# A change to a kernel

A Trainium2 kernel in Tile. Each change is traced through the code before it is run; then its result is given, and at the end why.

## The kernel

This version passes the check below.

~~~python
from collections import deque
from contextlib import ExitStack
import concourse.bass as bass
import concourse.tile as tile
from concourse import bass_isa, mybir
from concourse._compat import with_exitstack
F32 = mybir.dt.float32
I32 = mybir.dt.int32
U8 = mybir.dt.uint8
U16 = mybir.dt.uint16
AF = mybir.ActivationFunctionType
ALU = mybir.AluOpType
AX = mybir.AxisListType
PSUM = bass.MemoryType.PSUM
DRAM = bass.MemoryType.DRAM
P = 128
D = 256
H = 128
LA = 2
CH = 512
ALPHA = 0.01
BETA = 1.0 - ALPHA
LN_EPS = 1e-5
COS_EPS = 1e-4
TINY = 1e-37
MAGIC = 1597463007.0
@with_exitstack
def gnn_stack(ctx: ExitStack, tc: tile.TileContext, a: dict, N: int, out: bass.AP):
    nc = tc.nc
    NT = (N + P - 1) // P
    NP = NT * P
    NB = (NP + CH - 1) // CH
    LASTP = N - (NT - 1) * P
    assert LASTP == P - 1
    def bw(b):
        return min(CH, NP - b * CH)
    def tiles_of(b):
        return range(4 * b, min(4 * b + 4, NT))
    const = ctx.enter_context(tc.tile_pool(name="const", bufs=1))
    big = ctx.enter_context(tc.tile_pool(name="big", bufs=1))
    wts = ctx.enter_context(tc.tile_pool(name="wts", bufs=1))
    cols = ctx.enter_context(tc.tile_pool(name="cols", bufs=2))
    mpool = ctx.enter_context(tc.tile_pool(name="mpool", bufs=2))
    work = ctx.enter_context(tc.tile_pool(name="work", bufs=2))
    dram = ctx.enter_context(tc.tile_pool(name="dram", bufs=1, space=DRAM))
    ps_o = ctx.enter_context(tc.tile_pool(name="ps_o", bufs=5, space=PSUM))
    ps_b = ctx.enter_context(tc.tile_pool(name="ps_b", bufs=3, space=PSUM))
    def bank(name):
        return ps_b.tile([P, CH], F32, tag="pb", name=name)
    engines = mybir.EngineType
    start = tc.manual_schedule(
        engines={engines.PE, engines.Activation, engines.DVE, engines.Pool}
    )
    start.__enter__()
    ones = const.tile([P, P], F32, name="ones")
    nc.vector.memset(ones, 1.0)
    turned = bank("turned")
    for _ in range(8):
        nc.tensor.matmul(turned[:, :P], ones, ones, start=True, stop=True)
    count = const.tile([P, P], F32, name="count")
    nc.vector.memset(count[:, 0:1], 1.0)
    n = 1
    while n < P:
        nc.vector.tensor_scalar(
            count[:, n : 2 * n], count[:, :n], float(n), None, ALU.add
        )
        n *= 2
    part = const.tile([P, P], F32, name="part")
    nc.vector.memset(part, 1.0 / (4 * P))
    for k in range(4):
        nc.tensor.matmul(turned[:, :P], count, part, start=(k == 0), stop=(k == 3))
    ident = const.tile([P, P], F32, name="ident")
    nc.vector.tensor_tensor(ident, turned[:, :P], count, ALU.is_equal)
    ispad = ident[:, P - 1 : P]
    notpad = const.tile([P, 1], F32, name="notpad")
    nc.vector.tensor_scalar(notpad, ispad, -1.0, 1.0, ALU.mult, ALU.add)
    V = [
        [big.tile([P, D + 1], F32, name=f"v{i}_{t}") for t in range(NT)]
        for i in range(2)
    ]
    FT = [big.tile([P, 2, CH], F32, name=f"ft{g}") for g in range(NB)]
    mask_d = [dram.tile([P, NT * bw(b)], U8, name=f"mask_d{b}") for b in range(NB)]
    s_d = [dram.tile([1, bw(b)], F32, name=f"s_d{b}") for b in range(NB)]
    a_d = {k: dram.tile([1, 4 * P], F32, name=f"a_d{k}") for k in ("1", "3a", "3b", "3c")}
    x_d = {
        k: [dram.tile([P, D], F32, name=f"x{k}_d{t}") for t in range(NT)]
        for k in ("2", "3c")
    }
    def load(name, shape, src, pool=wts, tag=None):
        t = pool.tile(shape, F32, tag=tag or name, name=name)
        nc.sync.dma_start(t, src)
        return t
    def load_w(name, pool=wts, tag=None):
        src = a[name].rearrange("(h p) n -> p h n", p=P)
        return load("w_" + name, [P, 2, a[name].shape[1]], src, pool, tag)
    w = {}
    def rsqrt(dst, v, n):
        g = cols.tile([P, n], I32, tag="rs_g", name="rs_g")
        nc.vector.tensor_scalar(g, v.bitcast(I32), -0.5, MAGIC, ALU.mult, ALU.add)
        y = g.bitcast(F32)
        vh = cols.tile([P, n], F32, tag="rs_v", name="rs_v")
        nc.vector.tensor_scalar(vh, v, -0.5, None, ALU.mult)
        for k in range(3):
            q = cols.tile([P, n], F32, tag="rs_q", name="rs_q")
            nc.vector.tensor_tensor(q, y, y, ALU.mult)
            nc.vector.tensor_tensor(q, q, vh, ALU.mult)
            z = dst if k == 2 else cols.tile([P, n], F32, tag="rs_y", name="rs_y")
            nc.vector.scalar_tensor_tensor(z, q, 1.5, y, ALU.add, ALU.mult)
            y = z
    def times(wt, v):
        pr = bank("pr")
        for f in range(2):
            for h in range(2):
                nc.tensor.matmul(
                    pr[:, 2 * f : 2 * f + 2],
                    wt[:, h, f * P : (f + 1) * P],
                    v[:, 2 * h : 2 * h + 2],
                    start=(h == 0),
                    stop=(h == 1),
                )
        return pr[:, :4]
    def gat_rows(key, wt, v):
        c = wts.tile([P, 4], F32, tag="wa", name="wa")
        nc.scalar.copy(
            c.rearrange("p (i f) -> p f i", i=2),
            times(wt, v).rearrange("p (f i) -> p f i", i=2),
        )
        yield
        pr = bank("prt")
        nc.tensor.transpose(pr[:4, :P], c, ident)
        rt = wts.tile([4, P], F32, tag="rt", name="rt")
        nc.scalar.copy(rt, pr[:4, :P])
        nc.sync.dma_start(a_d[key].rearrange("o (c n) -> (o c) n", n=P), rt)
        r = wts.tile([P, 2, D], F32, tag="row_" + key, name="row_" + key)
        nc.sync.dma_start(
            r.rearrange("p i n -> p (i n)"),
            a_d[key].rearrange("o n -> (o n)").partition_broadcast(P),
        )
        w["row_" + key] = r
    def load_a(key):
        return load("a_" + key, [P, 4], a["a_" + key])
    def setup1():
        w["1"] = load_w("l1_w")
        wt = load_w("l1_wt", wts, "scratch0")
        v = load_a("1")
        yield
        yield from gat_rows("1", wt, v)
    def setup2():
        wq = load_w("l2_wq", wts, "scratch1")
        wk = load_w("l2_wk", wts, "scratch2")
        bq = load("bq", [P, 2], a["l2_bq"])
        w["v"] = load_w("l2_wvt")
        bv = wts.tile([P, D], F32, tag="bv", name="bv")
        nc.sync.dma_start(bv, a["l2_bv"].partition_broadcast(P))
        w["bv"] = bv
        yield
        pg = bank("pg")
        for f in range(2):
            for h in range(2):
                nc.tensor.matmul(
                    pg[:, f * D : (f + 1) * D],
                    wq[:, h, f * P : (f + 1) * P],
                    wk[:, h, :],
                    start=(h == 0),
                    stop=(h == 1),
                )
        G = wts.tile([P, 2, D], F32, tag="G", name="G")
        nc.scalar.copy(G.rearrange("p s d -> p (s d)"), pg)
        yield
        pu = bank("pu")
        for f in range(2):
            for h in range(2):
                nc.tensor.matmul(
                    pu[:, f : f + 1],
                    wk[:, h, f * P : (f + 1) * P],
                    bq[:, h : h + 1],
                    start=(h == 0),
                    stop=(h == 1),
                )
        u = wts.tile([P, 2], F32, tag="u", name="u")
        nc.scalar.copy(u, pu[:, :2])
        w["G"], w["u"] = G, u
    def setup3a():
        w0t = load_w("l3_w0t", wts, "scratch1")
        w1 = load_w("l3_w1", wts, "scratch2")
        w1t = load_w("l3_w1t", wts, "scratch0")
        v = load_a("3a")
        yield
        pw = bank("pw")
        for f in range(2):
            for h in range(2):
                nc.tensor.matmul(
                    pw[:, f * D : (f + 1) * D],
                    w0t[:, h, f * P : (f + 1) * P],
                    w1[:, h, :],
                    start=(h == 0),
                    stop=(h == 1),
                )
        w01 = wts.tile([P, 2, D], F32, tag="w01", name="w01")
        nc.scalar.copy(w01.rearrange("p s d -> p (s d)"), pw)
        w["3a"] = w01
        yield
        c = wts.tile([P, 4], F32, tag="w1a", name="w1a")
        nc.scalar.copy(c, times(w1t, v))
        yield
        yield from gat_rows("3a", w0t, c)
    def setup3(key, n):
        w[key] = load_w(f"l3_w{n}")
        wt = load_w(f"l3_w{n}t", wts, "scratch1")
        v = load_a(key)
        yield
        yield from gat_rows(key, wt, v)
    def setups():
        for g in (setup1(), setup2(), setup3a(), setup3("3b", 2), setup3("3c", 3)):
            yield from g
            yield
    xTs = {}
    def load_xT(g):
        wd = bw(g)
        xT = work.tile([P, 2, CH], F32, tag="x4k", name="xT", bufs=2)
        src = a["xT"].rearrange("(h p) n -> p h n", p=P)
        if g == 0:
            for q, c in ((nc.scalar, 0), (nc.sync, D)):
                q.dma_start(xT[:, :, c : c + D], src[:, :, c : c + D])
        else:
            nc.sync.dma_start(xT[:, :, :wd], src[:, :, g * CH : g * CH + wd])
        xTs[g] = xT
    def load_x(g):
        for t in tiles_of(g):
            nc.sync.dma_start(V[0][t][:, :D], a["x"][t * P : (t + 1) * P, :])
    def prep0(g):
        wd = bw(g)
        xT = xTs[g]
        ts_ = tiles_of(g)
        ss = cols.tile([P, 2, 4], F32, tag="ss", name="ss")
        if len(ts_) < 4:
            nc.vector.memset(ss, 1.0)
        qks = []
        def squares(k):
            for i in range(2):
                s = qks[k][:, i * H : (i + 1) * H]
                c = ss[:, i, k : k + 1]
                jk = work.tile([P, H], F32, tag=f"sq{i}", name=f"sq{i}", bufs=1)
                if g < 2 and i == 1:
                    nc.vector.tensor_tensor_reduce(
                        jk, s, s, 1.0, 0.0, ALU.mult, ALU.add, c
                    )
                else:
                    nc.scalar.activation(jk, s, AF.Square, accum_out=c)
        for k, t in enumerate(ts_):
            pm = bank("pqk")
            for h in range(2):
                nc.tensor.matmul(
                    pm[:, : 2 * H],
                    xT[:, h, k * P : (k + 1) * P],
                    w["qk"][:, h, :],
                    start=(h == 0),
                    stop=(h == 1),
                )
            tag, bufs = ("y", 6) if g % 2 else ("qk", 4)
            qk = work.tile([P, 2 * H], F32, tag=tag, name="qk", bufs=bufs)
            if g in (1, 2):
                nc.scalar.copy(qk, pm[:, : 2 * H])
            else:
                nc.vector.tensor_copy(qk, pm[:, : 2 * H])
            qks.append(qk)
            if g == 0:
                squares(k)
        yield
        if g > 0:
            for k in range(len(ts_)):
                squares(k)
            yield
        sf = ss.rearrange("p i k -> p (i k)")
        nc.vector.tensor_scalar(sf, sf, COS_EPS * COS_EPS, None, ALU.max)
        rn = cols.tile([P, 8], F32, tag="rn", name="rn")
        rsqrt(rn, sf, 8)
        if g == 1:
            yield
        for k in range(len(ts_)):
            for i in (1, 0):
                s = qks[k][:, i * H : (i + 1) * H]
                c = rn[:, 4 * i + k : 4 * i + k + 1]
                if i == 0:
                    nc.scalar.mul(s, s, c)
                else:
                    nc.vector.tensor_scalar(s, s, c, None, ALU.mult)
        yield
        for i in (1, 0):
            pt = bank("pqkT")
            for k, t in enumerate(ts_):
                s = qks[k][:, i * H : (i + 1) * H]
                nc.tensor.transpose(pt[:, k * P : (k + 1) * P], s, ident)
            if i == 1 and g == 0:
                nc.vector.tensor_copy(FT[g][:, i, :wd], pt[:, :wd])
            else:
                nc.scalar.copy(FT[g][:, i, :wd], pt[:, :wd])
    masks = {}
    def new_mask(b):
        return mpool.tile([P, NT * CH], U8, tag="mask", name="mask")
    def mask(b, j, n=1):
        wd = bw(b)
        return masks[b][:, j * wd : (j + n) * wd]
    def fetch_mask(b):
        m = new_mask(b)
        nc.sync.dma_start(m[:, : NT * bw(b)], mask_d[b])
        return m
    adj_sum = {}
    stages = {}
    adj_order = deque((b, j) for b in range(NB) for j in range(0, NT, 2))
    def load_adj():
        if not adj_order:
            return
        b, j = adj_order.popleft()
        wd = bw(b)
        st = work.tile([P, 2 * CH], I32, tag="stage", name="stage", bufs=3)
        src = a["adj_a"][b] if wd == CH else a["adj_z"]
        nc.sync.dma_start(st[:, : 2 * wd], src[:, j * wd : (j + 2) * wd])
        stages[b, j] = st
    def take_adj(b, j):
        wd = bw(b)
        st = stages.pop((b, j))[:, : 2 * wd]
        nc.vector.tensor_scalar(mask(b, j, 2), st, 0, None, ALU.is_gt)
        if j == 0:
            adj_sum[b] = st
        elif j == 2:
            acc = work.tile([P, 2 * CH], I32, tag="acc", name="acc", bufs=1)
            acc = acc[:, : 2 * wd]
            nc.vector.tensor_tensor(acc, adj_sum[b], st, ALU.add)
            adj_sum[b] = acc
        else:
            acc = adj_sum[b]
            nc.vector.tensor_tensor(acc, acc, st, ALU.add)
    anyadj = {}
    def sum_adj(b):
        wd = bw(b)
        acc = adj_sum.pop(b)
        af = work.tile([P, CH], F32, tag="e", name="af", bufs=5)
        nc.vector.tensor_tensor(
            af[:, :wd], acc[:, :wd], acc[:, wd : 2 * wd], ALU.add
        )
        n = len(tiles_of(b))
        pa = bank("pasum")
        for k in range(n):
            nc.tensor.transpose(
                pa[:, k * P : (k + 1) * P], af[:, k * P : (k + 1) * P], ident
            )
        am = cols.tile([P, 4], F32, tag="am0", name="am0")
        nc.vector.tensor_reduce(
            am[:, :n], pa[:, :wd].rearrange("p (k q) -> p k q", q=P), AX.X, ALU.add
        )
        nc.vector.tensor_scalar(am[:, :n], am[:, :n], 0.0, 0.5, ALU.is_gt, ALU.mult)
        anyadj[b] = am
    def masked(b, j, t_):
        wd = bw(b)
        e = work.tile([P, CH], F32, tag="e", name="e", bufs=5)
        nc.vector.scalar_tensor_tensor(
            e[:, :wd], t_[:, :wd], 0.0, mask(b, j), ALU.add, ALU.mult
        )
        return e
    def weights0(b, j):
        wd = bw(b)
        if j % 2 == 0:
            take_adj(b, j)
            load_adj()
        ps = bank("ps")
        nc.tensor.matmul(
            ps[:, :wd],
            FT[j // 4][:, 0, (j % 4) * P : (j % 4 + 1) * P],
            FT[b][:, 1, :wd],
            start=True,
            stop=True,
        )
        t_ = work.tile([P, CH], F32, tag="a", name="ex", bufs=3)
        nc.scalar.activation(t_[:, :wd], ps[:, :wd], AF.Exp)
        return masked(b, j, t_)
    gq = {}
    def block2(b):
        wd = bw(b)
        g = work.tile([P, 2, CH], F32, tag="x4k", name="gT", bufs=2)
        for o in range(2):
            pm = bank("pgq")
            for h in range(2):
                nc.tensor.matmul(
                    pm[:, :wd],
                    w["G"][:, h, o * P : (o + 1) * P],
                    FT[b][:, h, :wd],
                    start=(h == 0),
                    stop=(h == 1),
                )
            nc.scalar.activation(
                g[:, o, :wd], pm[:, :wd], AF.Identity, bias=w["u"][:, o : o + 1]
            )
            yield
        gm = cols.tile([P, 2], F32, tag="gm", name="gm")
        nc.vector.tensor_reduce(
            gm, g[:, :, :wd], AX.X, ALU.max, apply_absolute_value=True
        )
        nc.vector.tensor_tensor(gm, gm, gm, ALU.mult)
        g1 = cols.tile([P, 1], F32, tag="g1", name="g1")
        nc.vector.tensor_tensor(g1, gm[:, 0:1], gm[:, 1:2], ALU.add)
        yield
        pn = bank("pn")
        nc.tensor.matmul(pn[:, :1], ones, g1, start=True, stop=True)
        yield
        n2 = cols.tile([P, 1], F32, tag="n2", name="n2")
        nc.vector.tensor_scalar(n2, pn[:, :1], TINY, None, ALU.max)
        off = cols.tile([P, 1], F32, tag="off", name="off")
        rsqrt(off, n2, 1)
        nc.vector.tensor_tensor(off, off, n2, ALU.mult)
        nc.vector.tensor_scalar(off, off, -1.0, 80.0, ALU.mult, ALU.add)
        nc.vector.tensor_scalar(off, off, 0.0, None, ALU.min)
        gq[b] = g, off
    def weights2(b, j):
        wd = bw(b)
        g, off = gq[b]
        ps = bank("ps")
        for h in range(2):
            nc.tensor.matmul(
                ps[:, :wd],
                FT[j // 4][:, h, (j % 4) * P : (j % 4 + 1) * P],
                g[:, h, :wd],
                start=(h == 0),
                stop=(h == 1),
            )
        t_ = work.tile([P, CH], F32, tag="a", name="ex", bufs=3)
        nc.scalar.activation(
            t_[:, :wd], ps[:, :wd], AF.Exp, bias=off, scale=1.0 / D**0.5
        )
        return masked(b, j, t_)
    class Gat:
        def __init__(self, key):
            self.row = w["row_" + key]
            self.sd = cols.tile([P, 2, NT], F32, tag="sd", name="sd")
            self.th = cols.tile([P, NT], F32, tag="th", name="th")
            self.rh = cols.tile([P, NT], F32, tag="rh", name="rh")
            self.nrh = cols.tile([P, NT], F32, tag="nrh", name="nrh")
            self.u = {}
        def scores(self, t, x):
            for i in range(2):
                jk = work.tile([P, D], F32, tag="ejunk", name="ejunk", bufs=2)
                nc.vector.tensor_tensor_reduce(
                    jk,
                    x,
                    self.row[:, i, :],
                    1.0,
                    0.0,
                    ALU.mult,
                    ALU.add,
                    self.sd[:, i, t : t + 1],
                )
        def shift(self, n):
            mx = cols.tile([P, 2], F32, tag="mx", name="mx")
            nc.vector.tensor_reduce(mx, self.sd[:, :, :n], AX.X, ALU.max)
            am = cols.tile([P, 2], F32, tag="am", name="am")
            nc.gpsimd.partition_all_reduce(am, mx, P, bass_isa.ReduceOp.max)
            self.nd = cols.tile([P, 1], F32, tag="nd", name="nd")
            self.nc = cols.tile([P, 1], F32, tag="ncs", name="ncs")
            self.ub = cols.tile([P, 1], F32, tag="ub", name="ub")
            nc.vector.tensor_scalar(self.nd, am[:, 1:2], -BETA, None, ALU.mult)
            nc.vector.tensor_tensor(self.nc, am[:, 0:1], am[:, 1:2], ALU.add)
            nc.vector.tensor_scalar(
                self.nc, self.nc, -BETA, 60.0, ALU.mult, ALU.add
            )
            nc.vector.tensor_scalar(self.nc, self.nc, 0.0, None, ALU.min)
            nc.vector.tensor_tensor(self.ub, self.nc, self.nd, ALU.subtract)
        def keys(self, lo, hi):
            d = self.sd[:, 1, lo:hi]
            nc.scalar.activation(self.th[:, lo:hi], d, AF.Exp, bias=self.nd)
            nc.scalar.activation(
                self.rh[:, lo:hi], d, AF.Exp, bias=self.nc, scale=ALPHA
            )
            nc.vector.tensor_scalar(
                self.nrh[:, lo:hi], self.rh[:, lo:hi], -1.0, None, ALU.mult
            )
        def rows(self, b):
            n = len(tiles_of(b))
            pr = bank("psr")
            nc.tensor.transpose(pr[:n, :P], self.sd[:, 0, 4 * b : 4 * b + n], ident)
            r = cols.tile([4, P], F32, tag="srow", name="srow")
            nc.scalar.copy(r[:n], pr[:n, :P])
            nc.sync.dma_start(s_d[b].rearrange("o (k p) -> (o k) p", p=P), r[:n])
        def block(self, b):
            wd = bw(b)
            u = work.tile([P, CH], F32, tag="u", name="u", bufs=2)
            nc.sync.dma_start(
                u[:, :wd], s_d[b].rearrange("o n -> (o n)").partition_broadcast(P)
            )
            for _ in range(6):
                yield
            nc.scalar.activation(
                u[:, :wd], u[:, :wd], AF.Exp, bias=self.ub, scale=BETA
            )
            self.u[b] = u
        def weights(self, b, j):
            wd = bw(b)
            t_ = work.tile([P, CH], F32, tag="a", name="re", bufs=3)
            nc.scalar.activation(
                t_[:, :wd],
                self.u[b][:, :wd],
                AF.Relu,
                bias=self.nrh[:, j : j + 1],
                scale=self.th[:, j : j + 1],
            )
            e = work.tile([P, CH], F32, tag="e", name="e", bufs=5)
            nc.vector.scalar_tensor_tensor(
                e[:, :wd],
                t_[:, :wd],
                self.rh[:, j : j + 1],
                mask(b, j),
                ALU.add,
                ALU.mult,
            )
            return e
    def turn(x4, n, out):
        half = "p k (n t) -> p t k n"
        pl = work.tile([P, 4, 2, D], U16, tag="x4k", name="planes", bufs=2)
        for t in range(2):
            nc.scalar.copy(pl[:, :n, t, :], x4[:, :n, :].bitcast(U16).rearrange(half, t=2)[:, t])
        yield
        tr = work.tile([P, 16, P], U16, tag="stage", name="turned", bufs=3)
        nc.sync.dma_start_transpose(
            out=tr[:, : 4 * n, :], in_=pl[:, :n].rearrange("p k t n -> p (k t n)")
        )
        for _ in range(3):
            yield
        trv = tr[:, : 4 * n, :].rearrange("p (k t h) i -> p t k h i", t=2, h=2)
        for t in range(2):
            nc.vector.tensor_copy(out(t), trv[:, t])
        yield
    class Sum:
        def __init__(self):
            self.acc = cols.tile([P, D], F32, tag="xsum", name="xsum")
            nc.gpsimd.memset(self.acc, 0.0)
        def add(self, t, x):
            r = LASTP if t == NT - 1 else P
            nc.vector.tensor_tensor(self.acc[:r], self.acc[:r], x[:r], ALU.add)
        def close(self, v):
            pm = bank("pmean")
            nc.tensor.matmul(pm[:, :D], ones, self.acc, start=True, stop=True)
            row = work.tile([P, D], F32, tag="mrow", name="mrow", bufs=1)
            nc.scalar.mul(row, pm[:, :D], 1.0 / N)
            nc.sync.dma_start(v[P - 1 : P, :D], row[P - 1 : P, :])
    def finish(L, b, pos):
        cur, nxt = V[L.i % 2], V[(L.i + 1) % 2]
        ts_ = list(tiles_of(b))
        n = len(ts_)
        wd = bw(b)
        st = cols.tile([P, 4, 2], F32, tag="st", name="st")
        ys = []
        def stats(k):
            bn = cols.tile([P, nc.vector.BN_STATS_DIM], F32, tag="bn", name="bn")
            nc.vector.bn_stats(bn, ys[k])
            nc.vector.bn_aggr(st[:, k, :], bn)
        def follow(ks, vals):
            for k in ks:
                L.sum.add(ts_[k], vals[k])
                if L.gat_next is not None:
                    L.gat_next.scores(ts_[k], vals[k])
        if L.key == "0":
            am = anyadj.pop(b)[:, :n]
            z_ = cols.tile([P, 4], F32, tag="zc", name="zc")
            for k in range(n):
                nc.vector.tensor_scalar(
                    z_[:, k : k + 1], pos[k][:, D : D + 1], TINY, None, ALU.max
                )
            c1 = cols.tile([P, 4], F32, tag="c1", name="c1")
            nc.vector.reciprocal(c1[:, :n], z_[:, :n])
            nc.vector.tensor_tensor(c1[:, :n], c1[:, :n], am, ALU.mult)
            for k in range(n):
                y = work.tile([P, D], F32, tag="y", name="y", bufs=6)
                nc.scalar.mul(y, pos[k][:, :D], c1[:, k : k + 1])
                ys.append(y)
            yield
            z0 = cols.tile([P, 4], F32, tag="z0", name="z0")
            nc.vector.tensor_scalar(z0[:, :n], z_[:, :n], 0.1, None, ALU.is_lt)
            if b == NB - 1:
                nc.vector.tensor_tensor(
                    z0[:, n - 1 : n], z0[:, n - 1 : n], notpad, ALU.mult
                )
            c2 = cols.tile([P, 4], F32, tag="c2", name="c2")
            nc.vector.tensor_scalar(c2[:, :n], am, -1.0, 2.0, ALU.mult, ALU.add)
            for k, t in enumerate(ts_):
                nc.vector.scalar_tensor_tensor(
                    ys[k], cur[t][:, :D], c2[:, k : k + 1], ys[k], ALU.mult, ALU.add
                )
                if k % 2:
                    yield
            pl = bank("plone")
            nc.tensor.transpose(pl[:n, :P], z0[:, :n], ident)
            lone = cols.tile([4, P], U8, tag="lone", name="lone")
            nc.scalar.copy(lone[:n], pl[:n, :P])
            nc.sync.dma_start(mask_d[b], masks[b][:, : NT * wd])
            nc.sync.dma_start(
                mask_d[b][P - 1 : P, (NT - 1) * wd :].rearrange(
                    "o (k p) -> (o k) p", p=P
                ),
                lone[:n],
            )
            for k in range(n):
                stats(k)
                if k % 2:
                    yield
        else:
            p4 = work.tile([P, 4, D], F32, tag="stage", name="p4", bufs=3)
            for k, t in enumerate(ts_):
                ri = cols.tile([P, 1], F32, tag="ri", name="ri", bufs=4)
                nc.vector.tensor_scalar(
                    ri, pos[k][:, D : D + 1], TINY, None, ALU.max
                )
                nc.vector.reciprocal(ri, ri)
                nc.scalar.mul(p4[:, k, :], pos[k][:, :D], ri)
            if L.key in x_d:
                x4 = work.tile([P, 4, D], F32, tag="stage", name="x4", bufs=3)
                xr = [x4[:, k, :] for k in range(4)]
                for k, t in enumerate(ts_):
                    nc.sync.dma_start(xr[k], x_d[L.key][t])
            else:
                xr = [cur[t][:, :D] for t in ts_]
            yield
            es, pTs = {}, {}
            final = L.key == "3c" and b == NB - 1
            if L.key != "2" and not final:
                pT4 = work.tile([P, 4, 2, P], F32, tag="x4k", name="pT4", bufs=2)
                yield from turn(
                    p4,
                    n,
                    lambda t: pT4[:, :n].bitcast(U16).rearrange(
                        "p k h (i t) -> p t k h i", t=2
                    )[:, t],
                )
                pTs = {k: pT4[:, k] for k in range(n)}
            def turned(k):
                pt = bank("ppT")
                for h in range(2):
                    nc.tensor.transpose(
                        pt[:, h * P : (h + 1) * P], p4[:, k, h * P : (h + 1) * P], ident
                    )
                pT = work.tile([P, 2, P], F32, tag="y", name="pT", bufs=6)
                nc.vector.tensor_copy(pT.rearrange("p h n -> p (h n)"), pt[:, :D])
                pTs[k] = pT
            def projected(k):
                if L.key == "2":
                    src = p4[:, k, :]
                else:
                    pm = bank("pproj")
                    pT = pTs.pop(k)
                    for h in range(2):
                        nc.tensor.matmul(
                            pm[:, :D],
                            pT[:, h, :],
                            w[L.w][:, h, :],
                            start=(h == 0),
                            stop=(h == 1),
                        )
                    src = pm[:, :D]
                e = work.tile([P, D], F32, tag="elu_e", name="elu_e", bufs=2)
                nc.vector.tensor_scalar(e, src, 0.0, None, ALU.min)
                nc.scalar.activation(e, e, AF.Exp)
                if L.hidden:
                    y = work.tile([P, D], F32, tag="y", name="z", bufs=6)
                    nc.vector.tensor_scalar(y, src, 0.0, None, ALU.max)
                else:
                    y = work.tile([P, D], F32, tag="y", name="y", bufs=6)
                    nc.vector.scalar_tensor_tensor(
                        y, src, 0.0, xr[k], ALU.max, ALU.add
                    )
                es[k] = e
                ys.append(y)
            def activated(k):
                e, y = es.pop(k), ys[k]
                x = nxt[ts_[k]][:, :D] if L.hidden else y
                nc.vector.scalar_tensor_tensor(x, e, -1.0, y, ALU.add, ALU.add)
                if L.hidden:
                    follow([k], {k: x})
                else:
                    stats(k)
            for p in range(n + 2):
                if p >= 2:
                    activated(p - 2)
                if 1 <= p <= n:
                    projected(p - 1)
                if p < n and final:
                    turned(p)
                if p > 0 or final:
                    yield
        if not L.hidden:
            v = cols.tile([P, 4], F32, tag="var", name="var")
            nc.vector.tensor_scalar(v[:, :n], st[:, :n, 1], LN_EPS, None, ALU.add)
            r = cols.tile([P, 4], F32, tag="rstd", name="rstd")
            rsqrt(r[:, :n], v[:, :n], n)
            yield
            if L.key in ("1", "3c"):
                o4 = work.tile([P, 4, D], F32, tag="stage", name="o4", bufs=3)
                dsts = [o4[:, k, :] for k in range(n)]
            else:
                dsts = [nxt[t][:, :D] for t in ts_]
            for k, t in enumerate(ts_):
                nc.vector.tensor_scalar(
                    dsts[k],
                    ys[k],
                    st[:, k, 0:1],
                    r[:, k : k + 1],
                    ALU.subtract,
                    ALU.mult,
                )
                if L.key == "3c":
                    q = LASTP if t == NT - 1 else P
                    nc.sync.dma_start(out[t * P : t * P + q, :], dsts[k][:q])
                elif L.key in ("1", "2"):
                    nc.sync.dma_start(x_d["2" if L.key == "1" else "3c"][t], dsts[k])
                if k == 1:
                    yield
            if L.key == "3c":
                return
            yield
            if L.key == "1":
                yield from turn(
                    o4,
                    n,
                    lambda t: FT[b].bitcast(U16).rearrange(
                        "p h (k i t) -> p t k h i", k=4, t=2
                    )[:, t, :n],
                )
                for k, t in enumerate(ts_):
                    pm = bank("pv")
                    for h in range(2):
                        nc.tensor.matmul(
                            pm[:, :D],
                            FT[b][:, h, k * P : (k + 1) * P],
                            w["v"][:, h, :],
                            start=(h == 0),
                            stop=(h == 1),
                        )
                    nc.vector.tensor_tensor(nxt[t][:, :D], pm[:, :D], w["bv"], ALU.add)
                    if k % 2:
                        yield
                dsts = [nxt[t][:, :D] for t in ts_]
            for k in range(0, n, 2):
                follow((k, k + 1), dsts)
                yield
        if L.gat_next is not None:
            yield
            L.gat_next.rows(b)
        if b == NB - 1:
            L.sum.close(nxt[NT - 1])
            if L.gat_next is not None:
                L.gat_next.keys(ts_[0], NT)
        elif b == NB - 2 and L.gat_next is not None:
            L.gat_next.shift(ts_[-1] + 1)
            yield
            L.gat_next.keys(0, ts_[-1] + 1)
    class Layer:
        def __init__(self, i, key, gat=False, hidden=False):
            self.i, self.key, self.is_gat, self.hidden = i, key, gat, hidden
            self.w = key
            self.gat = self.gat_next = self.sum = None
    layers = [
        Layer(0, "0"),
        Layer(1, "1", gat=True),
        Layer(2, "2"),
        Layer(3, "3a", gat=True, hidden=True),
        Layer(4, "3b", gat=True, hidden=True),
        Layer(5, "3c", gat=True),
    ]
    pending = deque()
    def advance():
        while pending:
            try:
                next(pending[0])
                return
            except StopIteration:
                pending.popleft()
    def ahead(L, b):
        if L.is_gat:
            yield from L.gat.block(b)
        elif L.key == "2":
            yield from block2(b)
    steps = [(L, b, j) for L in layers for b in range(NB) for j in range(NT)]
    made = deque()
    def make(s):
        if s >= len(steps):
            return
        L, b, j = steps[s]
        if L.is_gat:
            made.append(L.gat.weights(b, j))
        else:
            made.append((weights0 if L.key == "0" else weights2)(b, j))
    for i in range(2):
        for t in range(NT):
            nc.gpsimd.memset(V[i][t][:, D : D + 1], 1.0)
    w["qk"] = load_w("l0_wqk")
    load_xT(0)
    load_xT(1)
    load_adj()
    load_x(0)
    load_adj()
    masks[0] = new_mask(0)
    prep = [prep0(0), prep0(1)]
    next(prep[0])
    next(prep[1])
    next(prep[0])
    next(prep[0], None)
    for s in range(LA):
        make(s)
    prep.pop(0)
    setup = setups()
    pre = iter(())
    for s, (L, b, j) in enumerate(steps):
        last = L.key == "3c"
        first = L.key == "0" and b == 0
        if j == 0:
            pos = [
                ps_o.tile([P, D + 1], F32, tag="po", name="po") for _ in tiles_of(b)
            ]
        if first:
            g, part = (j + 4) // 4, j % 4
            if part == 2 and g + 1 < NB:
                load_x(g + 1)
                if g + 2 < NB:
                    load_xT(g + 2)
                prep.append(prep0(g + 1))
                next(prep[-1])
                if g > 1:
                    next(prep[-1])
                else:
                    next(prep[0])
                    next(prep.pop(0), None)
            if j == 3:
                next(prep[0])
            if g < NB and g > 1 and part < 2:
                next(prep[0], None)
                if part == 1:
                    prep.pop(0)
        if j == 0 and first:
            load_x(1)
            load_xT(2)
            make(s + LA)
            next(prep[0])
        elif j == 1 and first:
            make(s + LA)
            next(prep[0])
        else:
            make(s + LA)
        for k in range(len(pos)):
            nc.tensor.matmul(
                pos[k],
                made[0][:, k * P : (k + 1) * P],
                V[L.i % 2][j],
                start=(j == 0),
                stop=(j == NT - 1),
            )
        made.popleft()
        if s == 3:
            start.__exit__(None, None, None)
        if L.key == "0" and j == NT - 1 - LA:
            sum_adj(b)
        advance()
        if L.key == "0" and b < NB - 1:
            if j == 8:
                masks[b + 1] = new_mask(b + 1)
        elif j == 8 and not (last and b == NB - 1):
            nb = (b + 1) % NB
            masks[nb] = fetch_mask(nb)
        if L.key == "0" and b >= 1 and j % 3 == 1:
            next(setup, None)
        nl, nb = (L, b + 1)
        if nb == NB:
            nl, nb = (None if last else layers[L.i + 1]), 0
        begin = 14
        if j == 20:
            while pending:
                advance()
        if nl is not None and nl.key != "0":
            if j == begin:
                pre = ahead(nl, nb)
            if j >= begin:
                next(pre, None)
        if j == NT - 1:
            if b == 0 and not last:
                nl = layers[L.i + 1]
                L.sum = Sum()
                if nl.is_gat:
                    if nl.key == "1":
                        while "row_1" not in w:
                            next(setup)
                    nl.gat = Gat(nl.key)
                    L.gat_next = nl.gat
            pending.append(finish(L, b, pos))
            advance()
    while pending:
        advance()
def kernel(**inputs):
    import numpy as np
    import concourse.bacc as bacc
    from concourse.bass_utils import run_bass_kernel_spmd
    g = {k: np.asarray(v) for k, v in inputs.items()}
    N = g["x"].shape[0]
    NT = (N + P - 1) // P
    NP = NT * P
    x = np.zeros((NP, D), np.float32)
    x[:N] = g["x"]
    adj = np.zeros((NP, NP), np.int32)
    adj[:N, :N] = g["adj"].T
    nf = NP // CH
    def blocks(cols, n, wd):
        return cols.reshape(NT, P, n, wd).transpose(2, 1, 0, 3).reshape(n, P, NT * wd)
    def acol(v):
        return np.asarray(v).reshape(2, 2, P).transpose(2, 1, 0).reshape(P, 4)
    arrays = {
        "x": x,
        "xT": x.T,
        "adj_a": blocks(adj[:, : nf * CH], nf, CH),
        "adj_z": blocks(adj[:, nf * CH :], 1, NP - nf * CH)[0],
        "l0_wqk": np.concatenate([g["L0_gnn_Wq"].T, g["L0_gnn_Wk"].T], axis=1),
        "l1_w": g["L1_gnn_W"],
        "l1_wt": g["L1_gnn_W"].T,
        "a_1": acol(g["L1_gnn_a"]),
        "l2_wq": g["L2_gnn_Wq"],
        "l2_wk": g["L2_gnn_Wk"],
        "l2_wvt": g["L2_gnn_Wv"].T,
        "l2_bq": g["L2_gnn_bq"].reshape(2, P).T,
        "l2_bv": g["L2_gnn_bv"],
        "l3_w0t": g["L3_gnn_W0"].T,
        "l3_w1": g["L3_gnn_W1"],
        "l3_w1t": g["L3_gnn_W1"].T,
        "a_3a": acol(g["L3_gnn_a1"]),
        "l3_w2": g["L3_gnn_W2"],
        "l3_w2t": g["L3_gnn_W2"].T,
        "a_3b": acol(g["L3_gnn_a2"]),
        "l3_w3": g["L3_gnn_W3"],
        "l3_w3t": g["L3_gnn_W3"].T,
        "a_3c": acol(g["L3_gnn_a3"]),
    }
    arrays = {"in_" + k: np.ascontiguousarray(v) for k, v in arrays.items()}
    nc = bacc.Bacc("TRN2", target_bir_lowering=False, num_devices=1)
    aps = {
        k[3:]: nc.dram_tensor(
            k, v.shape, mybir.dt.from_np(v.dtype), kind="ExternalInput"
        ).ap()
        for k, v in arrays.items()
    }
    o = nc.dram_tensor("out_x", g["x"].shape, F32, kind="ExternalOutput").ap()
    with tile.TileContext(nc) as tc:
        gnn_stack(tc, aps, N, o)
    r = run_bass_kernel_spmd(nc, [arrays], core_ids=[0])
    return r.results[0]["out_x"]
~~~

## The check

Each version is built for the chip and then run in the instruction-level simulator with its race detector on. The run must end, and the outputs must be finite and agree with the reference within bounds. A version can fail by a data race, a semaphore race, a deadlock, NaN or inf, wrong values, a read of memory that it has not written, or a refusal by the build. The simulator fills memory that was never written with NaN and refuses most reads of bytes that still belong to an earlier tile. Tile gives a tile its slot at its first write; tiles of one tag take their slots in the order in which the code first writes them, while other ready work may be reordered; a deadlock over slots is found when the kernel is built. The race detector takes semaphore waits and drains, with what follows from them, as order. Queue order serves between TensorE's matmuls and transposes, except in the row-tile case below; on another engine it does not order a compute instruction's write after an earlier compute instruction's read, whatever the distance. It also counts as data races, when nothing orders them, two engines on one PSUM bank and 32-partition quadrant, reads included; two matmuls from different row tiles of one tiling mode into one bank and quadrant; and two Pool instructions in which different Q7 cores both read or both write the same 16 partitions, the cores being counted from each operand's start partition. A wait on an engine's compute instruction covers its earlier compute instructions. Most reads of SBUF or PSUM bytes last written under another tensor's name are refused, padding included.

## Change 1, to the kernel above

~~~diff
--- before.py
+++ after.py
@@ -82,6 +82,7 @@
     mask_d = [dram.tile([P, NT * bw(b)], U8, name=f"mask_d{b}") for b in range(NB)]
     s_d = [dram.tile([1, bw(b)], F32, name=f"s_d{b}") for b in range(NB)]
     a_d = {k: dram.tile([1, 4 * P], F32, name=f"a_d{k}") for k in ("1", "3a", "3b", "3c")}
+    t_d = [dram.tile([P, 4 * H + 1], F32, name=f"t_d{p}") for p in range(NT // 2)]
     x_d = {
         k: [dram.tile([P, D], F32, name=f"x{k}_d{t}") for t in range(NT)]
         for k in ("2", "3c")
@@ -131,7 +132,8 @@
         rt = wts.tile([4, P], F32, tag="rt", name="rt")
         nc.scalar.copy(rt, pr[:4, :P])
         nc.sync.dma_start(a_d[key].rearrange("o (c n) -> (o c) n", n=P), rt)
-        r = wts.tile([P, 2, D], F32, tag="row_" + key, name="row_" + key)
+        tag = {"3b": "row_1", "3c": "row_3a"}.get(key, "row_" + key)
+        r = wts.tile([P, 2, D], F32, tag=tag, name="row_" + key)
         nc.sync.dma_start(
             r.rearrange("p i n -> p (i n)"),
             a_d[key].rearrange("o n -> (o n)").partition_broadcast(P),
@@ -204,14 +206,14 @@
         nc.scalar.copy(c, times(w1t, v))
         yield
         yield from gat_rows("3a", w0t, c)
-    def setup3(key, n):
-        w[key] = load_w(f"l3_w{n}")
+    def setup3(key, n, tag):
+        w[key] = load_w(f"l3_w{n}", wts, tag)
         wt = load_w(f"l3_w{n}t", wts, "scratch1")
         v = load_a(key)
         yield
         yield from gat_rows(key, wt, v)
     def setups():
-        for g in (setup1(), setup2(), setup3a(), setup3("3b", 2), setup3("3c", 3)):
+        for g in (setup1(), setup2(), setup3a()):
             yield from g
             yield
     xTs = {}
@@ -324,7 +326,7 @@
         if j == 0:
             adj_sum[b] = st
         elif j == 2:
-            acc = work.tile([P, 2 * CH], I32, tag="acc", name="acc", bufs=1)
+            acc = work.tile([P, 2 * CH], I32, tag="acc", name="acc", bufs=2)
             acc = acc[:, : 2 * wd]
             nc.vector.tensor_tensor(acc, adj_sum[b], st, ALU.add)
             adj_sum[b] = acc
@@ -512,6 +514,104 @@
                 ALU.mult,
             )
             return e
+    def combine(p, v):
+        b1, b2 = v[2 * p], v[2 * p + 1]
+        b11, b12, b21, b22 = b1[:, H:D], b1[:, :H], b2[:, H:D], b2[:, :H]
+        t = work.tile([P, 4 * H + 1], F32, tag="x4k", name="tsum", bufs=2)
+        t1, t2, t3, t4 = (t[:, c : c + H] for c in (0, H + 1, 2 * H + 1, 3 * H + 1))
+        nc.gpsimd.memset(t[:, H : H + 1], 1.0)
+        nc.vector.tensor_tensor(t1, b12, b11, ALU.subtract)
+        nc.vector.tensor_tensor(t2, b22, t1, ALU.subtract)
+        nc.vector.tensor_tensor(t3, b22, b12, ALU.subtract)
+        nc.vector.tensor_tensor(t4, t2, b21, ALU.subtract)
+        nc.sync.dma_start(t_d[p], t)
+    tsums = {}
+    def fetch_tsum(b, p):
+        t = work.tile([P, 4 * H + 1], F32, tag="tsum", name="tsums", bufs=3)
+        nc.sync.dma_start(t, t_d[p])
+        tsums[b, p] = t
+    def sums2(b, e1, e2):
+        hw = bw(b) // 2
+        x = work.tile([P, 4, D], F32, tag="acc", name="ssum", bufs=2)
+        s1, s2, s3, s4 = (x[:, i, :hw] for i in range(4))
+        e11, e21 = e1[:, :hw], e1[:, hw : 2 * hw]
+        e12, e22 = e2[:, :hw], e2[:, hw : 2 * hw]
+        nc.vector.tensor_tensor(s3, e11, e21, ALU.subtract)
+        nc.vector.tensor_tensor(s1, e21, e22, ALU.add)
+        nc.vector.tensor_tensor(s2, s1, e11, ALU.subtract)
+        nc.vector.tensor_tensor(s4, e12, s2, ALU.subtract)
+        return e11, e12, e22, s1, s2, s3, s4
+    def places(pos, b):
+        o = H + 1
+        m = {
+            1: ((0, 0, o), (0, o, o)),
+            2: ((0, 2 * o, o), (1, 0, o)),
+            5: ((1, o, o), (1, 2 * o, o)),
+            3: ((2, 0, H), (2, H, H)),
+            4: ((2, D, H), (2, D + H, H)),
+            6: ((3, 0, H), (3, H, H)),
+            7: ((3, D, H), (3, D + H, H)),
+        }
+        return {
+            k: [(g, pos[g][:, c : c + n]) for g, c, n in v[: bw(b) // D]]
+            for k, v in m.items()
+        }
+    def products2(pos, b, p, es, v):
+        e11, e12, e22, s1, s2, s3, s4 = es
+        t = tsums.pop((b, p))
+        b1, b2 = v[2 * p], v[2 * p + 1]
+        where = places(pos, b)
+        todo = []
+        for k, x, y in (
+            (1, e11, b1[:, H:]),
+            (2, e12, b2[:, H:]),
+            (4, e22, t[:, 3 * H + 1 :]),
+            (7, s3, t[:, 2 * H + 1 : 3 * H + 1]),
+            (5, s1, t[:, : H + 1]),
+            (6, s2, t[:, H + 1 : 2 * H + 1]),
+            (3, s4, b2[:, :H]),
+        ):
+            for i, (g, o) in enumerate(where[k]):
+                todo.append((g, o, x[:, i * P : (i + 1) * P], y))
+        banks = [t[0] for t in todo]
+        for i, (g, o, x, y) in enumerate(todo):
+            nc.tensor.matmul(
+                o,
+                x,
+                y,
+                start=(p == 0 and g not in banks[:i]),
+                stop=(p == NT // 2 - 1 and g not in banks[i + 1 :]),
+            )
+    def joined2(pos, b, c):
+        w_ = places(pos, b)
+        q = bw(b) // D
+        o = H + 1
+        def both(k):
+            bank_, at, n = {
+                1: (0, 0, o), 5: (1, o, o), 3: (2, 0, H), 4: (2, D, H), 6: (3, 0, H), 7: (3, D, H)
+            }[k]
+            v = pos[bank_][:, at : at + 2 * n].rearrange("p (s n) -> p s n", n=n)
+            return v[:, :q, :H]
+        c11, c12 = c[:, :q, H:], c[:, :q, :H]
+        c21, c22 = c[:, q : 2 * q, H:], c[:, q : 2 * q, :H]
+        add, sub = ALU.add, ALU.subtract
+        z = cols.tile([P, 4], F32, tag="zc", name="zs")
+        for i in range(q):
+            nc.vector.tensor_copy(z[:, i : i + 1], w_[1][i][1][:, H:])
+            nc.vector.tensor_tensor(
+                z[:, i : i + 1], z[:, i : i + 1], w_[2][i][1][:, H:], add
+            )
+            nc.vector.tensor_copy(z[:, q + i : q + i + 1], w_[5][i][1][:, H:])
+        nc.scalar.copy(c22, both(1))
+        for i in range(q):
+            nc.vector.tensor_tensor(c[:, i, H:], c22[:, i], w_[2][i][1][:, :H], add)
+        nc.vector.tensor_tensor(c22, c22, both(6), add)
+        nc.vector.tensor_tensor(c21, c22, both(7), add)
+        nc.vector.tensor_tensor(c12, c22, both(5), add)
+        nc.vector.tensor_tensor(c22, c21, both(5), add)
+        nc.vector.tensor_tensor(c21, c21, both(4), sub)
+        nc.vector.tensor_tensor(c12, c12, both(3), add)
+        return z[:, : 2 * q]
     def turn(x4, n, out):
         half = "p k (n t) -> p t k n"
         pl = work.tile([P, 4, 2, D], U16, tag="x4k", name="planes", bufs=2)
@@ -603,13 +703,20 @@
                     yield
         else:
             p4 = work.tile([P, 4, D], F32, tag="stage", name="p4", bufs=3)
-            for k, t in enumerate(ts_):
-                ri = cols.tile([P, 1], F32, tag="ri", name="ri", bufs=4)
-                nc.vector.tensor_scalar(
-                    ri, pos[k][:, D : D + 1], TINY, None, ALU.max
-                )
-                nc.vector.reciprocal(ri, ri)
-                nc.scalar.mul(p4[:, k, :], pos[k][:, :D], ri)
+            if L.key == "2":
+                z = joined2(pos, b, p4)
+                nc.vector.tensor_scalar(z, z, TINY, None, ALU.max)
+                nc.vector.reciprocal(z, z)
+                for k in range(n):
+                    nc.scalar.mul(p4[:, k, :], p4[:, k, :], z[:, k : k + 1])
+            else:
+                for k, t in enumerate(ts_):
+                    ri = cols.tile([P, 1], F32, tag="ri", name="ri", bufs=4)
+                    nc.vector.tensor_scalar(
+                        ri, pos[k][:, D : D + 1], TINY, None, ALU.max
+                    )
+                    nc.vector.reciprocal(ri, ri)
+                    nc.scalar.mul(p4[:, k, :], pos[k][:, :D], ri)
             if L.key in x_d:
                 x4 = work.tile([P, 4, D], F32, tag="stage", name="x4", bufs=3)
                 xr = [x4[:, k, :] for k in range(4)]
@@ -735,6 +842,8 @@
                     nc.vector.tensor_tensor(nxt[t][:, :D], pm[:, :D], w["bv"], ALU.add)
                     if k % 2:
                         yield
+                        if b < NB - 1:
+                            combine(t // 2, nxt)
                 dsts = [nxt[t][:, :D] for t in ts_]
             for k in range(0, n, 2):
                 follow((k, k + 1), dsts)
@@ -744,6 +853,9 @@
             L.gat_next.rows(b)
         if b == NB - 1:
             L.sum.close(nxt[NT - 1])
+            if L.key == "1":
+                yield
+                combine(NT // 2 - 1, nxt)
             if L.gat_next is not None:
                 L.gat_next.keys(ts_[0], NT)
         elif b == NB - 2 and L.gat_next is not None:
@@ -782,10 +894,16 @@
         if s >= len(steps):
             return
         L, b, j = steps[s]
+        if L.key == "2" and j % 2 == 0:
+            fetch_tsum(b, j // 2)
         if L.is_gat:
             made.append(L.gat.weights(b, j))
         else:
             made.append((weights0 if L.key == "0" else weights2)(b, j))
+            if L.key == "2" and j % 2:
+                e2, e1 = made.pop(), made.pop()
+                made.append(None)
+                made.append(sums2(b, e1, e2))
     for i in range(2):
         for t in range(NT):
             nc.gpsimd.memset(V[i][t][:, D : D + 1], 1.0)
@@ -810,9 +928,8 @@
         last = L.key == "3c"
         first = L.key == "0" and b == 0
         if j == 0:
-            pos = [
-                ps_o.tile([P, D + 1], F32, tag="po", name="po") for _ in tiles_of(b)
-            ]
+            wo, no = (CH, 4) if L.key == "2" else (D + 1, len(tiles_of(b)))
+            pos = [ps_o.tile([P, wo], F32, tag="po", name="po") for _ in range(no)]
         if first:
             g, part = (j + 4) // 4, j % 4
             if part == 2 and g + 1 < NB:
@@ -842,15 +959,18 @@
             next(prep[0])
         else:
             make(s + LA)
-        for k in range(len(pos)):
-            nc.tensor.matmul(
-                pos[k],
-                made[0][:, k * P : (k + 1) * P],
-                V[L.i % 2][j],
-                start=(j == 0),
-                stop=(j == NT - 1),
-            )
-        made.popleft()
+        es = made.popleft()
+        if L.key != "2":
+            for k in range(len(pos)):
+                nc.tensor.matmul(
+                    pos[k],
+                    es[:, k * P : (k + 1) * P],
+                    V[L.i % 2][j],
+                    start=(j == 0),
+                    stop=(j == NT - 1),
+                )
+        elif j % 2:
+            products2(pos, b, j // 2, es, V[L.i % 2])
         if s == 3:
             start.__exit__(None, None, None)
         if L.key == "0" and j == NT - 1 - LA:
@@ -862,7 +982,12 @@
         elif j == 8 and not (last and b == NB - 1):
             nb = (b + 1) % NB
             masks[nb] = fetch_mask(nb)
-        if L.key == "0" and b >= 1 and j % 3 == 1:
+        if (b, j) == (1, 0):
+            if L.key == "1":
+                setup = setup3("3b", 2, "w_l0_wqk")
+            elif L.key == "3a":
+                setup = setup3("3c", 3, "w_l1_w")
+        if b >= 1 and j % 3 == 1:
             next(setup, None)
         nl, nb = (L, b + 1)
         if nb == NB:
~~~

### Trace

1. Hunks in order.
- New DRAM tiles `t_d`, one [128, 513] per pair of key tiles.
- `gat_rows`: rows 3b and 3c take the slots of tags `row_1` and `row_3a`.
- `setup3` takes a tag; `setups()` stops after 3a.
- Tag `acc` goes from 1 to 2 bufs.
- New `combine`, `fetch_tsum` (tag `tsum`, 3 bufs), `sums2` (tag `acc`), `places`, `products2`, `joined2`.
- `finish`: layer 2 normalises through `joined2`; layer 1 calls `combine`.
- `make` turns two weight tiles into one bundle. `pos` becomes four [128, 512] tiles in layer 2. `setup` is replaced at (b, j) = (1, 0) of layers 1 and 3a.

2. Sizes. `LASTP == P - 1` holds, and q = `bw(b) // D` suits widths 512 and 256. N is not printed. `adj_z` and `len(ts_) < 4` point to a narrow last block of 256, so NT = 4m + 2. NT = 26 (NB = 7) fits the scale of the constants 14 and 20; it is taken below as an inference.

3. Space, since SBUF is crowded. In bytes per partition, padded to 32: const 2080; big 52·1056 + 7·4096 = 83584; wts 30464 − 8192 = 22272; masks 26624; work 65536 (with `acc` at 8192) + `tsum` 3·2080 = 71776; cols about 6208. The total is 212544 against about 208 KiB. It fits narrowly, if the wings of the estimate hold. PSUM stays at 5 + 3 banks, since a 512-float tile is exactly one bank.

4. Reused weights. Does 3b overwrite `row_1` while it is read? `row_1` is read in layer 0's `scores`, all flushed at `if j == 20` of layer 1, b = 0; the new setup starts at (1, 0). `row_3a` is read in layer 2's finishes, flushed in layer 3a, b = 0, before setup3("3c"). `w_l0_wqk` is dead after layer 0, and `w_l1_w` after layer 1's last finish. Three `next` calls per `yield` chain complete within one layer. Closed.

5. Algebra. s1 = A21+A22, s2 = s1−A11, s3 = A11−A21, s4 = A12−s2; t1 = B12−B11, t2 = B22−t1, t3 = B22−B12, t4 = t2−B21. `joined2` forms c11 = P1+P2, U2 = P1+P6, U3 = U2+P7, c12 = U2+P5+P3, c22 = U3+P5, c21 = U3−P4. This is Winograd's form and is right in exact arithmetic. The denominators are the ones columns of P1+P2 for the first half and of P5 for the second: `t[:, : H + 1]` ends in the memset 1.0. Correct.

6. PSUM. Bank 0 holds P1 at 0 and 129 and P2's first at 258. Bank 1 holds P2's second at 0 and P5 at 129 and 258. Banks 2 and 3 are cut into four 128s. All are disjoint columns. `start` is set only on the first matmul of a bank at p = 0, so later groups find clear bits and overwrite, which is the idiom the Trainium skill's PSUM page gives. TensorE order on one bank is queue order. For q = 1 bank 1 starts with P5, through `g not in banks[:i]`. Closed.

7. Who writes `t_d[p]` before `fetch_tsum`? For b < NB−1 `combine` runs inside layer 1. For the last block, n = 2, the segments of `finish` count 1 + 5 + 3 + 1 + 1 + 1 + 5 + 1 + 1 yields to `close`, then one more: `combine` runs in the 21st advance. The first advance is at j = NT−1, so the 21st is at j = 19 of layer 2, b = 0. The last fetch is in `make` at j = NT−4 = 22. Write precedes read for NT = 26 (with NT = 22 it would not). Within `combine`, `nxt[NT-1]` row 127 comes after `close`'s DMA, which Tile tracks.

8. Slots. `made` gets None then a bundle, so pops stay aligned. At most two `ssum` tiles live (p and p+1), matching 2 bufs; at most two `tsums` are held before the pop, under 3. `tsum` in `x4k` is freed by its store DMA while `gT` holds the other slot. No cycle. Operands: each tensor_tensor in `joined2` has one PSUM input, the other in SBUF; GpSimd memsets only SBUF.

9. The pad query, partition 127 of tile NT−1, in the last block. Its adjacency column is zero by `adj = np.zeros`, and the lone mark is removed by `z0[:, n - 1 : n] ... notpad`. So its mask column is all zero and its weights e21, e22 are exactly 0. In the old code its sum is 0 and 0·(1/TINY) = 0. Does the new code still give 0?

10. With q = 1 the pad query is in the second half, paired with row 127 of tile NT−2, a real node with weights a = A11. For that row s1 = 0, s2 = −a, s3 = a. Then c22 = P1 + P6 + P7 + P5 = Σ a·b11 − Σ a·t2 + Σ a·t3. In exact arithmetic it is 0. In fp32 t2 and t3 are rounded separately and the three products are accumulated in separate PSUM columns, so a residue of about 1e-7 to 1e-5 remains. The same holds for c21 = U3 − P4. It vanishes only if that node has no neighbour in any even tile.

11. Its denominator is P5's ones column, Σ s1·1 = 0 exactly. `nc.vector.tensor_scalar(z, z, TINY, None, ALU.max)` gives 1e-37 and the reciprocal 1e37. `nc.scalar.mul(p4[:, k, :], ...)` makes the row about 1e30 to 1e32. Then y = max(src, 0) + x is of that size, and `bn_stats`/`bn_aggr` forms a variance near 1e60 or more, beyond fp32: inf. `rsqrt` then multiplies by vh = −inf and yields inf or NaN.

12. Is the row discarded? `Sum.add` uses `x[:r]` with r = 127, and `close` overwrites V's row 127. But `follow` calls `L.gat_next.scores(ts_[k], vals[k])` on all 128 partitions, before `close`. So `sd[127, :, NT-1]` is non-finite, and `keys(ts_[0], NT)` carries it into `th` and `rh`. In layer 3a, `(t_ + rh) * mask` at partition 127 gives NaN even for mask 0, and the matmul contracts that partition into every query. The damage reaches the real outputs.

13. Weighing. The algebra, banks, slots and reuse close; the narrow space total and NT = 26 are estimates. The fault met is the pad query: an exact zero over TINY becomes a rounding residue over TINY, overflowing in the layer norm. It depends on data only through node row 127 of tile NT−2 having an even-tile neighbour, which is likely, and not on the schedule. The forecast is that inf or NaN turns up in layer 2's last block and spreads.

Verdict before the run: it produces NaN or inf (chance of passing: 17 in 100).

### Result

The version produced NaN or inf.

~~~text
NonfiniteError: bn_10515 has 2 nonfinite elements, 0.26041666666666663%
~~~

## Trying a fix

Step 11 found this fault. 0.2604% is 2 of 768, a [128, 6] `bn` tile; two nonfinite entries fit two half-row second moments on one overflowing pad row. The reciprocal of the pad query's sum must become zero, as `z0` is cleared with `notpad` in layer 0.

~~~diff
--- before.py
+++ after.py
@@ -708,4 +708,8 @@
                 nc.vector.tensor_scalar(z, z, TINY, None, ALU.max)
                 nc.vector.reciprocal(z, z)
+                if b == NB - 1:
+                    nc.vector.tensor_tensor(
+                        z[:, n - 1 : n], z[:, n - 1 : n], notpad, ALU.mult
+                    )
                 for k in range(n):
                     nc.scalar.mul(p4[:, k, :], p4[:, k, :], z[:, k : k + 1])
~~~

`notpad` is exactly 0 at partition 127 and 1 elsewhere, so 1e37 becomes 0, the finite residue becomes 0, and the row entering the layer norm equals the old one. Real queries keep their scale, and no tile is added. The remaining risk is hidden until now: rounding of the recombined products for real queries with small sums, or a late race or reuse fault in layers 3a to 3c. Both look unlikely. Chance of passing: 85 in 100.

The patched version passed the check.

The pass confirms that, with the pad query's reciprocal zeroed, outputs are finite and within bounds, and that the check finds no fault in layers 3a to 3c, in the slots or by a race; on a chip it was not run. The patch cures the fault and gives up no part of the change. It adds one small Vector multiply in layer 2's last block. The "second moments" reading rests on a `bn` entry layout that is not printed.

## Why change 1 failed

The deciding rule is fp32 arithmetic in the code itself: a sum that cancels only in exact arithmetic can leave a residue, and the reciprocal of a floor as small as `TINY` can raise that residue until its square overflows. Before the change, the pad query's own zero weights made every product zero, so 1/`TINY` did no harm. A chip's outputs would be expected to suffer too: the Trainium skill's Vector engine page gives fp32 compute, and partition 127 feeds `scores` and later matmuls.

The trace in hindsight. The forecast was right; steps 9 to 11 decided it, and they hold. Step 8 is wrong on one point: with NT = 26 the last pair's `tsum` is first written at j = 19 of layer 2's block 0, after `gT` of block 1 has taken the second `x4k` slot at j = 14. Both slots are then held by `gT` tiles, and it waits for block 0's `gT`, which is last read by the weights made at j = 23. That read does not depend on this `tsum`, so the finding of no cycle stands.

Recounted: 19 yields come before `close`, so `combine` falls in the 21st advance, at j = 19, before the fetch at j = 22. Steps 2, 3 and 7 rest on NT = 26, an inference, as the magnitudes in steps 10 and 11 rest on estimates. The first result settles that the build accepts the space; the spread in step 12 was not reached. The patched version's pass supports the algebra, the bank layout, the reuse of weight slots and the order of `t_d` writes and reads.

To carry over. When a plain product is replaced by a Strassen-like form, look for rows that relied on an exact zero, such as a masked pad row divided by a tiny floor, because cancellation can leave a residue there.
